# A change to a kernel

A Trainium2 kernel in raw Bass. Each change is traced through the code before it is run; then its result is given, and at the end why.

## The inputs

From the reference program:

~~~python
kernel_name = 'mk_decoder_preln_d1_seqx_r4_6ab490'
~~~

The reference program's inputs, by name, type and shape:

~~~text
x: float32 [8, 256, 512]
ctx_2048: float32 [8, 256, 512]
L0_attn_w_qkv: float32 [1536, 512]
L0_attn_w_out: float32 [512, 512]
L0_xattn_encoding: float32 [2, 1, 1, 512, 16]
L0_xattn_Wq: float32 [256, 256]
L0_xattn_bq: float32 [256]
L0_xattn_Wk: float32 [256, 256]
L0_xattn_bk: float32 [256]
L0_xattn_Wv: float32 [256, 256]
L0_xattn_bv: float32 [256]
L0_xattn_Wm: float32 [256, 256]
L0_xattn_bm: float32 [256]
L0_ffn_Wg: float32 [16, 512]
L0_ffn_W1: float32 [16, 352, 512]
L0_ffn_W3: float32 [16, 352, 512]
L0_ffn_W2: float32 [16, 512, 352]
L0_ffn_Ws1: float32 [704, 512]
L0_ffn_Ws3: float32 [704, 512]
L0_ffn_Ws2: float32 [512, 704]
~~~

## The kernel

This version passes the check below. Parts that the changes do not touch are left out, as marked.

~~~python
import numpy as np
import concourse.bass as bass
from concourse import mybir
from contextlib import ExitStack
P = 128
B, S, D = 8, 256, 512
T = B * S
NT = T // P
H = 16
G = 512
DC = D // P
HD = D // H
CH = S
CC = CH // P
XHD = CH // H
E, GR, EG = 16, 4, 4
# ... lines 17 to 19 left out
I = 352
IC = (I + P - 1) // P
IP = IC * P
I_ROWS = [min(P, I - c * P) for c in range(IC)]
EW = 2 * DC * I
WC = EW + IC * D
PIECES = [(c * 2 * I, 2 * I) for c in range(DC)] + [(EW + n * IC * D // 2, IC * D // 2) for n in range(2)]
NP = len(PIECES)
MAX_TILES = T * TOPK // P + E
TILES = 2 * ((MAX_TILES + 1) // 2) + 4
# ... lines 30 to 38 left out
QB, PB, PR = 96, 96, 97
F32 = mybir.dt.float32
F16 = mybir.dt.float16
# ... lines 42 to 47 left out
    def __init__(self, engine, sem, per_round=0, turn=0):
        self.engine, self.sem, self.n = engine, sem, 0
# ... lines 50 to 56 left out
def split_product(nc, out, lhs, rhs, chunks):
    last = None
    for c in range(chunks):
        for n, (a, b) in enumerate(PRODUCTS):
            last = nc.tensor.matmul(out, lhs(a, c), rhs(b, c), start=(c == 0 and n == 0),
                                    stop=(c == chunks - 1 and n == len(PRODUCTS) - 1))
    return last
def layer_norm(nc, name, x_sb, xn, ident, rows=None, source=None, before=lambda block: None, after=lambda block: None):
    with ExitStack() as ctx:
        sb = lambda n, s, d: ctx.enter_context(nc.sbuf_tensor(f"{name}_{n}", s, d))
        sem = lambda n: ctx.enter_context(nc.semaphore(f"{name}_{n}"))
# ... lines 68 to 73 left out
        turned = ctx.enter_context(nc.psum_tensor(f"{name}_turned", [P, 4, 2, DC, P], F16))
# ... lines 75 to 78 left out
        block = ctx.enter_context(nc.Block())
        @block.sync
        def _(sp):
            if source is not None:
                for q in range(4):
                    sp.dma_start(x_sb[:, 4 * q:4 * q + 4, :],
                                 source[4 * q:4 * q + 4].rearrange("t p d -> p t d")).then_inc(loaded[q], 16)
        before(block)
        @block.vector
        def _(dve):
# ... lines 89 to 105 left out
            def keep_rows(t):
                dve.wait_ge(low_ready, t + 1)
                nc.vector.tensor_copy(rows[:, t, :, :], pair[:, t % 4, :, :]).then_inc(row_kept, 1)
# ... lines 109 to 121 left out
        def _(act):
            act.wait_ge(moments_ready, 1)
            nc.scalar.activation(std[:, :], std[:, :], ACT.Sqrt).then_inc(std_ready, 1)
            def keep(t):
                act.wait_ge(turn_ready, t + 1)
                nc.scalar.activation(
                    xn[:, :, :, t * P:(t + 1) * P].rearrange("p h c n -> p (h c) n"),
                    turned[:, t % 4, :, :, :].rearrange("p h c n -> p (h c) n"), ACT.Copy).then_inc(stored, 1)
            for t in range(NT):
                act.wait_ge(norm_ready, t + 1)
                if t >= 4:
                    act.wait_ge(turn_ready, t - 3)
                    if rows is not None:
                        act.wait_ge(row_kept, t - 3)
                nc.scalar.activation(pair[:, t % 4, 0, :], norm[:, t % 4, :], ACT.Copy).then_inc(high_ready, 1)
                if t >= 2:
                    keep(t - 2)
            keep(NT - 2)
            keep(NT - 1)
        @block.tensor
        def _(pe):
            for t in range(NT):
                pe.wait_ge(low_ready, t + 1)
                if t >= 4:
                    pe.wait_ge(stored, t - 3)
                for h in range(2):
                    for c in range(DC):
                        last = nc.tensor.transpose(turned[:, t % 4, h, c, :],
                                                   pair[:, t % 4, h, c * P:(c + 1) * P], ident[:, :])
                last.then_inc(turn_ready, 1)
        after(block)
class WeightSplit:
    def __init__(self, nc, ctx):
        self.nc = nc
        self.loaded = [ctx.enter_context(nc.semaphore(f"split_loaded{n}")) for n in range(DC + 1)]
        self.high_ready = ctx.enter_context(nc.semaphore("split_high_ready"))
        self.low_ready = ctx.enter_context(nc.semaphore("split_low_ready"))
        self.loads, self.done = [0] * (DC + 1), 0
    def __call__(self, jobs, block=None):
# ... lines 161 to 167 left out
    def programs(self, block, jobs, arrived, done):
        nc, loaded, high_ready, low_ready = self.nc, self.loaded, self.high_ready, self.low_ready
        @block.sync
        def _(sp):
            for n, (dram, raw, _pair) in enumerate(jobs):
                sp.dma_start(raw, dram).then_inc(loaded[n], 16)
        @block.scalar
        def _(act):
            for n, (_dram, raw, pair) in enumerate(jobs):
                act.wait_ge(loaded[n], arrived[n])
                nc.scalar.activation(pair[0], raw, ACT.Copy).then_inc(high_ready, 1)
        @block.gpsimd
        def _(pool):
            for n, (_dram, raw, pair) in enumerate(jobs):
                pool.wait_ge(high_ready, done + n + 1)
                nc.gpsimd.tensor_tensor(pair[1], raw, pair[0], ALU.subtract).then_inc(low_ready, 1)
def self_attention(nc, split, x_sb, ident, x_dram, wqkv_dram, wout_dram, slot_rows, slot_outs, cleared):
    SCALE = float(HD) ** -0.5
    with ExitStack() as ctx:
        sb = lambda n, s, d: ctx.enter_context(nc.sbuf_tensor(f"sa_{n}", s, d))
        pb = lambda n, s, d: ctx.enter_context(nc.psum_tensor(f"sa_{n}", s, d))
        sem = lambda n: ctx.enter_context(nc.semaphore(f"sa_{n}"))
# ... lines 190 to 197 left out
        with ExitStack() as raws:
            raw = raws.enter_context(nc.sbuf_tensor("sa_raw", [P, DC, 3 * D], F32))
# ... lines 200 to 235 left out
            def _(pool):
                nc.gpsimd.memset(mask4[:, :, :], 0.0).then_inc(made, 1)
                nc.gpsimd.memset(mask2[:, :, :, :], 0.0).then_inc(made, 1)
                nc.gpsimd.memset(maskt[:, :, :], 0.0).then_inc(made, 1)
                nc.gpsimd.memset(identb[:, :], 0.0).then_inc(made, 1)
                nc.gpsimd.memset(ones[:, :], 1.0).then_inc(made_f, 1)
                nc.gpsimd.memset(zeros[:, :], 0.0).then_inc(made_f, 1)
                pool.wait_ge(made, 4)
                nc.gpsimd.affine_select(out=mask4[:, :, :], in_=mask4[:, :, :], compare_op=ALU.is_ge, fill=MASKED,
                                        base=0, pattern=[[0, 4], [-1, P]], channel_multiplier=1).then_inc(made_f, 1)
                nc.gpsimd.affine_select(out=mask2[:, :, 1, :], in_=mask2[:, :, 1, :], compare_op=ALU.is_ge, fill=MASKED,
                                        base=0, pattern=[[0, 2], [-1, P]], channel_multiplier=1).then_inc(made_f, 1)
                nc.gpsimd.affine_select(out=maskt[:, 0:3:2, :], in_=maskt[:, 0:3:2, :], compare_op=ALU.is_ge, fill=MASKED,
                                        base=0, pattern=[[0, 2], [1, P]], channel_multiplier=-1).then_inc(made_f, 1)
                nc.gpsimd.affine_select(out=identb[:, :], in_=identb[:, :], compare_op=ALU.not_equal, fill=1.0,
                                        base=0, pattern=[[-1, P]], channel_multiplier=1).then_inc(made_f, 1)
            @block.vector
            def _(dve):
                nc.vector.memset(ks[PB:PR, :, :], 1.0).then_inc(made_f, 1)
        block = ctx.enter_context(nc.Block())
        @block.tensor
        def _(pe):
            with pe.Fori(0, T // G) as g:
                def unit(u, lhs, rhs):
                    pe.wait_ge(proj_free, UNITS * g + u + 1)
                    split_product(nc, proj[:, u % 2, :], lhs, rhs, DC).then_inc(proj_done, 1)
# ... lines 262 to 268 left out
                for bb in range(2):
                    for hq in range(4):
                        for part in range(3):
# ... lines 272 to 279 left out
                            for k in range(heads):
                                h = 4 * hq + (2 * (part - 1) if part else 0) + k
                                last = nc.tensor.matmul(bank[:, k * keys:(k + 1) * keys],
# ... lines 283 to 285 left out
                            last.then_inc(score_done, 1)
# ... lines 287 to 290 left out
                for t in range(4):
                    last = nc.tensor.transpose(mtp[:, t * P:(t + 1) * P], nm[:, t, :], ident[:, :])
                last.then_inc(mt_done, 1)
                def transposed_scores(p):
# ... lines 295 to 297 left out
                    for i in range(2):
# ... lines 299 to 304 left out
                        last = nc.tensor.matmul(bank[:, S:S + P], ks[0:PR, h, k0 + P:k0 + S],
                                                qs[0:PR, h, k0 + P:k0 + S], start=False, stop=True,
                                                skip_group_check=True)
                    last.then_inc(st_done, 1)
                def values(qd):
# ... lines 310 to 315 left out
                    for out, values_of in zip(weighed(hq), (True, False)):
                        for kt in range(2):
                            for j in range(4):
# ... lines 319 to 322 left out
                                last = nc.tensor.matmul(out[j * HD:(j + 1) * HD, cols], lhs,
# ... lines 324 to 326 left out
                    last.then_inc(pv_done, 1)
# ... lines 328 to 339 left out
        def _(dve):
            dve.sem_inc(proj_free, 2)
            dve.sem_inc(norm_done, 1)
            with dve.Fori(0, T // G) as g:
                link = Chain(dve, dve_chain, DVE_LINKS, g)
                for u in range(2 * DC):
                    dve.wait_ge(high_ready, 2 * DC * g + u + 1)
                    nc.vector.tensor_tensor(qk[:, 1, u, :], proj[:, u % 2, :], qk[:, 0, u, :],
                                            ALU.subtract).then_inc(proj_free, 1)
                for t in range(4):
                    dve.wait_ge(proj_done, UNITS * g + 2 * DC + t + 1)
# ... lines 351 to 382 left out
        def _(act):
            with act.Fori(0, T // G) as g:
                for u in range(2 * DC):
                    act.wait_ge(proj_done, UNITS * g + u + 1)
                    nc.scalar.activation(qk[:, 0, u, :], proj[:, u % 2, :], ACT.Copy).then_inc(high_ready, 1)
                act.wait_ge(mt_done, g + 1)
                nc.scalar.activation(mt[:, :], pv[0:H, 0:G // 2].bitcast(F16), ACT.Copy).then_inc(mt_ready, 1)
                def high(hq):
                    act.wait_ge(norm_done, 4 * g + hq + 2)
                    nc.scalar.activation(yt[:, 0, hq, :], yf[:, hq % 2, :], ACT.Copy).then_inc(y_high, 1)
                for p in range(PAIRS):
                    act.wait_ge(st_done, PAIRS * g + p + 1)
                    if p >= 4:
                        act.wait_ge(pv_done, 8 * g + p // 2 - 1)
                    nc.scalar.activation(pt[:, p % 4, :, 0:3 * P], sc[:, 2 * (p % 2):2 * (p % 2) + 2, 0:3 * P],
                                         ACT.Exp, scale=SCALE).then_inc(exp_done, 1)
                    if p % 4 == 3 and p > 3:
                        high(p // 4 - 1)
                high(3)
        @block.gpsimd
        def _(pool):
            with pool.Fori(0, T // G) as g:
                for hq in range(4):
                    pool.wait_ge(y_high, 4 * g + hq + 1)
                    nc.gpsimd.tensor_tensor(yt[:, 1, hq, :], yf[:, hq % 2, :], yt[:, 0, hq, :],
                                            ALU.subtract).then_inc(y_low, 1)
            pool.wait_ge(cleared, 16 * (CLEARS + 1) * T // G)
        @block.sync
        def _(sp):
            with sp.Fori(0, T // G) as g:
                for side in range(2):
                    sp.wait_ge(proj_free, UNITS * g + 2 + DC * (side + 1))
                    for part in range(2):
                        sp.dma_start(scratch[part, side * D:(side + 1) * D].rearrange("(c p) n -> p c n", p=P),
                                     qk[:, part, side * DC:(side + 1) * DC, :]).then_inc(spilled, 16)
# ... lines 418 to 433 left out
def row_moments(nc, name, x_sb, mean, rstd, beside):
    with ExitStack() as ctx:
        sb = lambda n, s, d: ctx.enter_context(nc.sbuf_tensor(f"{name}_{n}", s, d))
        sem = lambda n: ctx.enter_context(nc.semaphore(f"{name}_{n}"))
# ... lines 438 to 441 left out
        block = ctx.enter_context(nc.Block())
        beside(block)
        @block.vector
        def _(dve):
            link = Chain(dve, dve_chain)
            for t in range(NT):
                link(nc.vector.bn_stats(stats[:, t, :], x_sb[:, t, :]))
            dve.wait_ge(dve_chain, NT)
            for t in range(NT):
                link(nc.vector.bn_aggr(moments[:, t, :], stats[:, t, :]))
            dve.wait_ge(dve_chain, 2 * NT)
            nc.vector.tensor_scalar(std[:, :], moments[:, :, 1], EPS, None, ALU.add).then_inc(moments_ready, 1)
            link(nc.vector.tensor_copy(mean[:, :], moments[:, :, 0]))
            dve.wait_ge(std_ready, 1)
            nc.vector.reciprocal(rstd[:, :], std[:, :])
        @block.scalar
        def _(act):
            act.wait_ge(moments_ready, 1)
            nc.scalar.activation(std[:, :], std[:, :], ACT.Sqrt).then_inc(std_ready, 1)
def cross_attention(nc, split, x_sb, ctx_dram, enc_dram, w_dram, b_dram, bv_dram, wm_dram, bm_dram, we_dram, we_pairs):
    SCALE = float(XHD) ** -0.5
    BANKS, QUADS = 4 * H, 16
    SR, TR, VR = 2, 3, 1
# ... lines 465 to 468 left out
    with ExitStack() as ctx:
        sb = lambda n, s, d: ctx.enter_context(nc.sbuf_tensor(f"ca_{n}", s, d))
        pb = lambda n, s, d: ctx.enter_context(nc.psum_tensor(f"ca_{n}", s, d))
        sem = lambda n: ctx.enter_context(nc.semaphore(f"ca_{n}"))
# ... lines 473 to 476 left out
        with ExitStack() as raws:
            raw = raws.enter_context(nc.sbuf_tensor("ca_raw", [P, 3, CC, CH], F32))
# ... lines 479 to 507 left out
        turned = sb("turned", [P, G // 32, 32], F32)
# ... lines 509 to 529 left out
        w_loaded, w_stored = [sem(f"w_loaded{k}") for k in range(3)], [sem(f"w_stored{k}") for k in range(2)]
# ... lines 531 to 534 left out
            def _(sp):
                for f in range(2):
                    for j in range(8):
                        sp.dma_start(freq[j * XHD:(j + 1) * XHD, f, :], enc_dram[f]).then_inc(loads, 16)
                sp.dma_start(bqk[:, :], b_dram).then_inc(loads, 16)
                sp.dma_start(bm[:, :], bm_dram).then_inc(loads, 16)
                sp.dma_start(bv[:, :, :].rearrange("p h d -> p (h d)"), bv_dram).then_inc(loads, 16)
                sp.wait_ge(loads, 16 * 19)
            @block.gpsimd
            def _(pool):
                nc.gpsimd.memset(identh[:, :], 0.0).then_inc(made, 1)
                nc.gpsimd.memset(va[:, :, :, :], 1.0).then_inc(signed, 1)
                nc.gpsimd.memset(quot[:, :, :], 0.0).then_inc(signed, 1)
                pool.wait_ge(made, 1)
                nc.gpsimd.affine_select(out=identh[:, :], in_=identh[:, :], compare_op=ALU.not_equal, fill=1.0,
                                        base=0, pattern=[[-1, P]], channel_multiplier=1).then_inc(signed, 1)
                nc.gpsimd.iota(signi[:, :], pattern=[[0, 1]], base=0, channel_multiplier=1).then_inc(made, 1)
            @block.vector
            def _(dve):
                one_pair = float(np.array([1, 1], np.float16).view(np.float32)[0])
                for tile, rows, value in ((qs, PB, 0.0), (ks, PR, one_pair)):
                    nc.vector.memset(tile[4 * XHD:rows, :, :, :].rearrange("p s h n -> p (s h n)").bitcast(F32), value
                                     ).then_inc(signed, 1)
                dve.wait_ge(made, 2)
                nc.vector.tensor_scalar(signi[:, :], signi[:, :], 1, None, ALU.bitwise_and).then_inc(made, 1)
                dve.wait_ge(made, 3)
                nc.vector.tensor_scalar(sign[:, :], signi[:, :], 2.0, -1.0, ALU.mult, ALU.add).then_inc(made, 1)
                dve.wait_ge(made, 4)
                dve.wait_ge(loads, 16 * 19)
                nc.vector.tensor_scalar(freq[:, 1, :], freq[:, 1, :], sign[:, 0:1], None, ALU.mult).then_inc(made, 1)
        block = ctx.enter_context(nc.Block())
# ... lines 566 to 577 left out
        def _(pe):
            def turn(b, s, attend, maxima, projects, _pairs):
# ... lines 580 to 613 left out
                def turn_maxima():
                    pe.wait_ge(neg_ready, c + 1)
                    mtp = sc[0:H, 0, 0:G // 2].bitcast(F16)
                    for t in range(4):
                        last = nc.tensor.transpose(mtp[:, t * P:(t + 1) * P], nm[:, t, :], identh[:, :])
                    last.then_inc(mt_done, 1)
# ... lines 620 to 627 left out
                def weigh_values(qd):
# ... lines 629 to 634 left out
                    for j in range(4):
                        last = nc.tensor.matmul(pv[j * 32:(j + 1) * 32, hq % VR, :], va[:, kt, 4 * hq + j, :],
                                                pt[:, (4 * qd + j) % 8, :], start=(kt == 0),
                                                stop=(kt == 3), skip_group_check=True, tile_position=(0, j * 32))
                    last.then_inc(pv_done, 1)
# ... lines 640 to 666 left out
        def _(dve):
            dve.sem_inc(turned_out, VR)
            dve.sem_inc(res_done, 2)
            def normalise(j, c):
                nc.vector.tensor_scalar(norm[:, j, :], x_sb[:, 2 * c + j, :], mean[:, bass.ds(2 * c + j, 1)],
                                        rstd[:, bass.ds(2 * c + j, 1)], ALU.subtract, ALU.mult).then_inc(norm_ready, 1)
            for j in range(CC):
                normalise(j, 0)
            def turn(b, s, attend, maxima, projects, pairs):
# ... lines 676 to 692 left out
                def divide(hq):
# ... lines 694 to 697 left out
                    link.then_wait(nc.vector.reciprocal(rden[:, :], turned[:, :, XHD]))
# ... lines 699 to 743 left out
        def _(act):
            def split_piece(b, m):
                n = PIECES[m % NP][1]
                act.wait_ge(w_loaded[m % 3], 16 * (WP // 3 * b + m // 3 + 1))
                act.wait_ge(w_stored[m % 2], 16 * (WP // 2 * b + m // 2 + 1))
                nc.scalar.activation(wpair[:, m % 2, 0, 0:n], wraw[:, m % 3, 0:n], ACT.Copy).then_inc(w_high, 1)
            def x_high_part(j, c):
                act.wait_ge(norm_ready, 2 * c + j + 1)
                nc.scalar.activation(xn[:, 0, j, :], norm[:, j, :], ACT.Copy).then_inc(x_high, 1)
            def c_high_part(f, parity, used):
# ... lines 754 to 756 left out
                nc.scalar.activation(cx[:, parity, 0, :, :], rawc[:, :, :], ACT.Copy).then_inc(c_high, 1)
            act.sem_inc(w_stored[0], 16)
            act.sem_inc(w_stored[1], 16)
# ... lines 760 to 762 left out
            def turn(b, s, attend, maxima, projects, pairs):
# ... lines 764 to 770 left out
                def high_part(u):
# ... lines 772 to 774 left out
                    nc.scalar.activation(qk[:, 0, u, :], tf[:, u, :], ACT.Copy).then_inc(high_ready, 1)
                def y_high_part(hq):
                    act.wait_ge(norm_done, 4 * b + hq + 1)
                    nc.scalar.activation(yt[:, 0, hq, :], yf[:, hq % 2, :], ACT.Copy).then_inc(y_high, 1)
# ... lines 779 to 794 left out
                if maxima:
                    act.wait_ge(mt_done, c + 1)
                    nc.scalar.activation(mt[:, :], sc[0:H, 0, 0:G // 2].bitcast(F16), ACT.Copy).then_inc(mt_ready, 1)
# ... lines 798 to 803 left out
        def _(pool):
# ... lines 805 to 811 left out
            pool.sem_inc(w_low, 1)
# ... lines 813 to 848 left out
        def _(sp):
# ... lines 850 to 852 left out
            def load_piece(b, m):
                at, n = PIECES[m % NP]
                sp.dma_start(wraw[:, m % 3, 0:n], we_dram[2 * b + m // NP, :, at:at + n]).then_inc(w_loaded[m % 3], 16)
            def store_piece(b, m):
                at, n = PIECES[m % NP]
# ... lines 858 to 898 left out
            for k in range(2):
                sp.wait_ge(w_stored[k], 16 * (WP // 2 * B + 1))
                sp.wait_ge(w_loaded[k], 16 * (WP // 3 * B + 1))
class SharedExpert:
# ... lines 903 to 905 left out
    def __init__(self, nc, ctx, name, expert, xn, we_dram, sems, turn, beside):
        self.nc, self.xn, self.turn = nc, xn, turn
        self.units, self.tiles = turn * self.HIDDEN, turn * NT
        sb = lambda n, s, d: ctx.enter_context(nc.sbuf_tensor(f"{name}_{n}", s, d))
        pb = lambda n, s, d: ctx.enter_context(nc.psum_tensor(f"{name}_{n}", s, d))
        pair = sb("pair", [P, 2, WC], F16)
        halves = [(0, EW), (EW, WC)]
        with nc.sbuf_tensor(f"{name}_raw", [P, WC], F32) as raw:
# ... lines 914 to 920 left out
        self.ab = pb("ab", [P, 2, 2, G], F32)
# ... lines 922 to 926 left out
    def semaphores(nc, ctx):
        return [ctx.enter_context(nc.semaphore(f"sh_{n}"))
# ... lines 929 to 940 left out
    def tensor(self, pe, between=lambda g: None):
        nc = self.nc
        if self.turn == 0:
            pe.sem_inc(self.lin_done, 2)
        def hidden(g):
            for c in range(IC):
                n, rows = g * IC + c, I_ROWS[c]
                pe.wait_ge(self.lin_done, self.units + n + 1)
                for j in range(2):
                    last = split_product(nc, self.ab[0:rows, n % 2, j, :],
                                         lambda a, d: self.up[:, a, d, j, c * P:c * P + rows],
                                         lambda b, d: self.xn[:, b, d, g * G:(g + 1) * G], DC)
                last.then_inc(self.ab_done, 1)
        hidden(0)
        for g in range(self.ROUNDS):
# ... lines 956 to 959 left out
            for t in range(4):
                n = 4 * g + t
                if n >= 2:
                    pe.wait_ge(self.added, self.tiles + n - 1)
                split_product(nc, self.yp[:, n % 2, :],
                              lambda a, c: self.ht[0:I_ROWS[c], g % 2, a, c, t * P:(t + 1) * P],
                              lambda b, c: self.down[0:I_ROWS[c], b, c, :], IC).then_inc(self.y_done, 1)
    def scalar(self, act):
        nc = self.nc
        for n in range(self.HIDDEN):
            g, c, rows, k = n // IC, n % IC, I_ROWS[n % IC], n % 2
            act.wait_ge(self.ab_done, self.units + n + 1)
# ... lines 972 to 974 left out
            nc.scalar.activation(self.lin[0:rows, k, :], self.ab[0:rows, k, 1, :], ACT.Copy).then_inc(self.lin_done, 1)
            self.wait_product(act, n)
            if g >= 2:
                act.wait_ge(self.y_done, self.tiles + 4 * (g - 1))
# ... lines 979 to 992 left out
    def add(self, dve, x_sb, tile):
        dve.wait_ge(self.y_done, self.tiles + tile + 1)
        self.nc.vector.tensor_tensor(x_sb[:, tile, :], self.yp[:, tile % 2, :], x_sb[:, tile, :],
                                     ALU.add).then_inc(self.added, 1)
def route_and_share(nc, split, sems, ident, x_sb, xn, rows, route, wg_dram, we_dram, slot_rows, cleared):
    with ExitStack() as ctx:
        sb = lambda n, s, d: ctx.enter_context(nc.sbuf_tensor(f"ro_{n}", s, d))
        pb = lambda n, s, d: ctx.enter_context(nc.psum_tensor(f"ro_{n}", s, d))
        sem = lambda n: ctx.enter_context(nc.semaphore(f"ro_{n}"))
        raw = sb("raw", [P, DC, E], F32)
        wg = sb("wg", [P, 2, DC, E], F16)
        router = (wg_dram.rearrange("(c p) e -> p c e", p=P), raw[:, :, :], (wg[:, 0], wg[:, 1]))
        normalise = lambda jobs: layer_norm(nc, "fx_ln", x_sb, xn, ident, rows=rows,
                                            before=lambda block: split([router] + jobs, block))
        shared = SharedExpert(nc, ctx, "sh0", E, xn, we_dram, sems, 0, normalise)
        logits = pb("logits", [P, NT, E], F32)
        places = pb("places", [P, 2, NT, E], F32)
        lg = sb("lg", [P, NT, E], F32)
        s = sb("s", [P, NT, E], F32)
        col = sb("col", [P, NT], F32)
        gs = sb("gs", [P, NT, GR], F32)
        cmp = sb("cmp", [P, NT, E, E], BF16)
        eq = sb("eq", [P, NT, E, E], BF16)
        rank = sb("rank", [P, NT, E], F32)
        before = sb("before", [P, E, E], BF16)
        earlier = sb("earlier", [P, P], BF16)
        every = sb("every", [P, P], BF16)
        chosen = sb("chosen", [P, NT, E], F32)
        chosen16 = sb("chosen16", [P, NT, E], BF16)
        tile_base = sb("tile_base", [P, NT + 1, E], F32)
        totals = sb("totals", [P, NT, E], F32)
        counts = sb("counts", [P, E], I32)
        tiles = sb("tiles", [P, E], F32)
        ends = sb("ends", [P, E], F32)
        base = sb("base", [P, E], F32)
        ones = sb("ones", [P, E], F32)
        slot1 = sb("slot1", [P, NT, E], F32)
        top = sb("top", [P, NT, 8], F32)
        hit = sb("hit", [P, NT, E], F32)
        tile_no = sb("tile_no", [1, TILES], F32)
        passed = sb("passed", [1, TILES, E], F32)
        owner = sb("owner", [1, TILES], F32)
        packed = sb("packed", [1, TILES], F32)
# ... lines 1036 to 1038 left out
        block = ctx.enter_context(nc.Block())
        @block.gpsimd
        def _(pool):
            nc.gpsimd.memset(before[:, :, :], 1.0).then_inc(made, 1)
            nc.gpsimd.memset(earlier[:, :], 1.0).then_inc(made, 1)
            nc.gpsimd.memset(every[:, :], 1.0).then_inc(made, 1)
            nc.gpsimd.iota(tile_no[:, :], pattern=[[1, TILES]], base=0, channel_multiplier=0,
                           allow_small_or_imprecise_dtypes=True).then_inc(made, 1)
            pool.wait_ge(made, 4)
            nc.gpsimd.affine_select(out=before[:, :, :], in_=before[:, :, :], compare_op=ALU.is_gt, fill=0.0,
                                    base=0, pattern=[[1, E], [-1, E]], channel_multiplier=0).then_inc(made, 1)
            nc.gpsimd.affine_select(out=earlier[:, :], in_=earlier[:, :], compare_op=ALU.is_gt, fill=0.0,
                                    base=0, pattern=[[1, P]], channel_multiplier=-1).then_inc(made, 1)
            sends = [(t, k) for t in range(NT) for k in range(TOPK)]
            for n in range(shared.by_pool):
                shared.product(pool, nc.gpsimd, n)
                shared.low_part(pool, nc.gpsimd, n)
            pool.wait_ge(routed, 1)
            for t, k in sends:
                nc.gpsimd.indirect_dma_start(
                    out=slot_rows, out_offset=bass.IndirectOffsetOnAxis(ap=route["index"][:, t, k:k + 1], axis=0),
                    in_=rows[:, t, :, :].rearrange("p h d -> p (h d)"), in_offset=None).then_inc(sent, 16)
            pool.wait_ge(sent, 16 * len(sends))
        @block.tensor
        def _(pe):
            for t in range(NT):
                last = split_product(nc, logits[:, t, :], lambda a, c: xn[:, a, c, t * P:(t + 1) * P],
                                     lambda b, c: wg[:, b, c, :], DC)
            last.then_inc(logits_ready, 1)
            def between(g):
                if g != 0:
                    return
                pe.wait_ge(masks_ready, 1)
                flat = chosen16[:, :, :].rearrange("p t e -> p (t e)")
                nc.tensor.matmul(places[:, 0, :, :].rearrange("p t e -> p (t e)"), earlier[:, :], flat,
                                 start=True, stop=True)
                nc.tensor.matmul(places[:, 1, :, :].rearrange("p t e -> p (t e)"), every[:, :], flat,
                                 start=True, stop=True).then_inc(placed, 1)
            shared.tensor(pe, between)
        @block.vector
        def _(dve):
# ... lines 1080 to 1084 left out
            bc = col[:, :].rearrange("p (t o) -> p t o", o=1).to_broadcast([P, NT, E])
# ... lines 1086 to 1110 left out
            ranks(lg[:, :, :], E)
# ... lines 1112 to 1121 left out
            step(nc.vector.tensor_copy(tiles[:, :], counts[:, :]))
            step(nc.vector.tensor_scalar(tiles[:, :], tiles[:, :], 1.0, None, ALU.max))
            step(nc.vector.tensor_tensor_scan(ends[:, :], ones[:, :], tiles[:, :], 0.0, ALU.mult, ALU.add))
            step(nc.vector.tensor_tensor(base[:, :], ends[:, :], tiles[:, :], ALU.subtract))
            step(nc.vector.tensor_scalar(base[:, :], base[:, :], float(P), 1.0, ALU.mult, ALU.add))
            step(nc.vector.tensor_tensor(slot1[:, :, :], places[:, 0, :, :], tile_base[:, 0:NT, :], ALU.add))
            step(nc.vector.tensor_tensor(slot1[:, :, :], slot1[:, :, :],
                                         base[:, :].rearrange("p (o e) -> p o e", o=1).to_broadcast([P, NT, E]), ALU.add))
            step(nc.vector.tensor_tensor(slot1[:, :, :], slot1[:, :, :], chosen[:, :, :], ALU.mult))
            for t in range(NT):
                link(nc.vector.max(top[:, t, :], slot1[:, t, :]))
            dve.wait_ge(chain, link.n)
            step(nc.vector.tensor_scalar(route["index"][:, :, :], top[:, :, 0:TOPK], -1.0, None, ALU.add))
            nc.vector.memset(hit[:, :, :], 0.0).then_inc(routed, 1)
            for t in range(4):
                shared.add(dve, x_sb, t)
            dve.wait_ge(routed, 1)
            for k in range(TOPK):
                tk = top[:, :, k:k + 1].to_broadcast([P, NT, E])
                step(nc.vector.tensor_tensor(hit[:, :, :], slot1[:, :, :], tk, ALU.is_equal))
                step(nc.vector.tensor_tensor(hit[:, :, :], hit[:, :, :], s[:, :, :], ALU.mult))
                step(nc.vector.reduce_sum(route["weight"][:, :, k], hit[:, :, :], AX.X))
            step(nc.vector.tensor_copy(route["ends"][:, :], ends[0:1, :]))
            step(nc.vector.tensor_tensor(
                passed[:, :, :], tile_no[:, :].rearrange("p (t o) -> p t o", o=1).to_broadcast([1, TILES, E]),
                ends[0:1, :].rearrange("p (o e) -> p o e", o=1).to_broadcast([1, TILES, E]), ALU.is_ge))
            step(nc.vector.reduce_sum(owner[:, :], passed[:, :, :], AX.X))
            step(nc.vector.tensor_scalar(owner[:, :], owner[:, :], float(E - 1), None, ALU.min))
            step(nc.vector.scalar_tensor_tensor(packed[:, 0:TILES - 2], owner[:, 2:TILES], float(OWNER),
                                                owner[:, 1:TILES - 1], ALU.mult, ALU.add))
            step(nc.vector.scalar_tensor_tensor(packed[:, 0:TILES - 2], packed[:, 0:TILES - 2], float(OWNER),
                                                owner[:, 0:TILES - 2], ALU.mult, ALU.add))
            step(nc.vector.tensor_copy(route["owners"][:, 0:TILES - 2], packed[:, 0:TILES - 2]))
            step(nc.vector.tensor_scalar(route["pairs"][:, :], ends[0:1, E - 1:E], 1.0, None, ALU.add))
            step(nc.vector.tensor_scalar(route["pairs"][:, :], route["pairs"][:, :], 1, None, ALU.arith_shift_right))
            for g in range(1, shared.ROUNDS):
                for n in range(g * IC + IC, min(g * IC + 2 * IC, shared.HIDDEN)):
                    shared.product(dve, nc.vector, n)
                    shared.low_part(dve, nc.vector, n)
                for t in range(4 * g, 4 * g + 4):
                    shared.add(dve, x_sb, t)
        @block.scalar
        def _(act):
            act.wait_ge(shifted, 1)
# ... lines 1166 to 1171 stand in the diff
        sem = lambda n: ctx.enter_context(nc.semaphore(f"re_{n}"))
# ... lines 1173 to 1180 stand in the diff
        ht = sb("ht", [P, 2, 2 * IC, P], F16)
# ... lines 1182 to 1194 stand in the diff
        def turns(engine):
# ... lines 1196 to 1240 stand in the diff
                pe.wait_ge(h_low, tile + 1)
                pe.wait_ge(ht_ready, tile + 1)
                for h in range(2):
                    for c in range(IC):
                        last = nc.tensor.transpose(ht_ps[0:I_ROWS[c], h * IC + c, :],
                                                   hp[:, s, h, c * P:c * P + I_ROWS[c]], ident[:, :])
                last.then_inc(h_turned, 1)
            def output(s, slot, tile):
                pe.wait_ge(ht_ready, tile + 2)
                pe.wait_ge(ys_ready, tile + 1)
                split_product(
                    nc, yp[:, s, :], lambda a, c: ht[0:I_ROWS[c], s, a * IC + c, :],
                    lambda b, c: down[0:I_ROWS[c], bass.ds(slot, 1), b, c, :].rearrange("p o d -> p (o d)"), IC
                ).then_inc(y_done, 1)
# ... lines 1255 to 1296 stand in the diff
                    act.wait_ge(ab_done, tile + 1)
# ... lines 1298 to 1305 stand in the diff
        @block.vector
        def _(dve):
            dve.sem_inc(ht_ready, 1)
            dve.sem_inc(ys_ready, 2)
            for s in range(2):
                dve.sem_inc(y_stored[s], 16)
            nc.vector.memset(ht_ps[:, :, :].rearrange("p c n -> p (c n)").bitcast(F32), 0.0).then_inc(clean, 1)
            n = turns(dve)
            with dve.Fori(0, n) as i:
                for s in range(2):
                    tile = 2 * i + s
                    dve.wait_ge(gate_ready, tile + 1)
                    nc.vector.tensor_tensor(hf[:, s, :], ab[:, s, 1, 0:I], gate[:, s, :], ALU.mult).then_inc(h_ready, 1)
                    dve.wait_ge(h_high, tile + 1)
                    nc.vector.tensor_tensor(hp[:, s, 1, :], hf[:, s, :], hp[:, s, 0, :], ALU.subtract).then_inc(h_low, 1)
                    dve.wait_ge(h_turned, tile + 1)
                    dve.wait_ge(y_done, tile + 1)
                    nc.vector.tensor_copy(ht[:, s, :, :], ht_ps[:, 0:2 * IC, :]).then_inc(ht_ready, 1)
                    dve.wait_ge(y_done, tile + 3)
                    dve.wait_ge(y_stored[s], 16 * i + 16)
                    nc.vector.tensor_copy(ys[:, s, :], yp[:, s, :]).then_inc(ys_ready, 1)
# ... lines 1327 to 1333 stand in the diff
    with ExitStack() as ctx:
        sb = lambda n, s, d: ctx.enter_context(nc.sbuf_tensor(f"co_{n}", s, d))
        sem = lambda n: ctx.enter_context(nc.semaphore(f"co_{n}"))
        shared = SharedExpert(nc, ctx, "sh1", E + 1, xn, we_dram, sems, 1, routed)
        yg = sb("yg", [P, RING, D], F32)
        fetched = [sem(f"fetched{r}") for r in range(RING)]
        used, ready, stored = sem("used"), sem("ready"), sem("stored")
        fetches = [(t, k) for t in range(NT) for k in range(TOPK)]
        block = ctx.enter_context(nc.Block())
        @block.gpsimd
        def _(pool):
            for m, (t, k) in enumerate(fetches):
                if m >= RING:
                    pool.wait_ge(used, m - RING + 1)
                nc.gpsimd.indirect_dma_start(
                    out=yg[:, m % RING, :], out_offset=None, in_=slot_outs,
                    in_offset=bass.IndirectOffsetOnAxis(ap=route["index"][:, t, k:k + 1], axis=0)
                ).then_inc(fetched[m % RING], 16)
        @block.tensor
        def _(pe):
            shared.tensor(pe)
        @block.scalar
        def _(act):
            shared.scalar(act)
        @block.vector
        def _(dve):
            def combine(count):
                for m in order[:count]:
                    t, k = fetches[m]
                    dve.wait_ge(fetched[m % RING], 16 * (m // RING + 1))
                    nc.vector.scalar_tensor_tensor(x_sb[:, t, :], yg[:, m % RING, :], route["weight"][:, t, k:k + 1],
                                                   x_sb[:, t, :], ALU.mult, ALU.add).then_inc(used, 1)
                    dve.wait_ge(used, m + 1)
                del order[:count]
            order = list(range(len(fetches)))
            for g in range(shared.ROUNDS + 1):
# ... lines 1370 to 1374 left out
                if g >= 1:
                    for t in range(4 * g - 4, 4 * g):
                        dve.wait_ge(used, len(fetches) - len(order))
                        shared.add(dve, x_sb, t)
                        dve.wait_ge(shared.added, shared.tiles + t + 1)
            combine(len(order))
        @block.sync
        def _(sp):
            for t in range(0, NT, 4):
                sp.wait_ge(used, TOPK * (t + 4))
                sp.wait_ge(shared.added, shared.tiles + t + 4)
                sp.dma_start(out_dram[t:t + 4].rearrange("t p d -> p t d"), x_sb[:, t:t + 4, :]).then_inc(stored, 16)
            sp.wait_ge(stored, 16 * (NT // 4))
def decoder_block(nc, a):
    with ExitStack() as ctx:
        sb = lambda n, s, d: ctx.enter_context(nc.sbuf_tensor(n, s, d))
        x_sb = sb("x_sb", [P, NT, D], F32)
        ident = sb("ident", [P, P], F16)
# ... lines 1393 to 1395 left out
        we_pairs = nc.dram_tensor("we_pairs", (E, P, 2, WC), F16).ap()
        slot_rows = nc.dram_tensor("slot_rows", (TILES * P, 2 * D), F16).ap()
        slot_outs = nc.dram_tensor("slot_outs", (TILES * P, D), F32).ap()
        with nc.Block() as block:
            @block.gpsimd
            def _(pool):
                nc.gpsimd.memset(ident[:, :], 0.0).then_inc(made, 1)
                pool.wait_ge(made, 1)
                nc.gpsimd.affine_select(out=ident[:, :], in_=ident[:, :], compare_op=ALU.not_equal, fill=1.0,
                                        base=0, pattern=[[-1, P]], channel_multiplier=1).then_inc(made, 1)
        self_attention(nc, split, x_sb, ident, a["x"], a["wqkv"], a["wout"], slot_rows, slot_outs, cleared)
        cross_attention(nc, split, x_sb, a["ctx"], a["enc"], a["wx"], a["bx"], a["bv"], a["wm"], a["bm"], a["we"], we_pairs)
        with ExitStack() as ffn:
            sf = lambda n, s, d: ffn.enter_context(nc.sbuf_tensor(n, s, d))
            xn = sf("fx_xn", [P, 2, DC, T], F16)
            sems = SharedExpert.semaphores(nc, ffn)
            route = {
                "index": sf("fx_index", [P, NT, TOPK], I32),
                "weight": sf("fx_weight", [P, NT, TOPK], F32),
                "owners": sf("fx_owners", [1, TILES], I32),
                "ends": sf("fx_ends", [1, E], I32),
                "pairs": sf("fx_pairs", [1, 1], I32),
            }
            with nc.sbuf_tensor("fx_rows", [P, NT, 2, D], F16) as rows:
                route_and_share(nc, split, sems, ident, x_sb, xn, rows, route, a["wg"], a["we"], slot_rows, cleared)
            combine_and_share(nc, sems, x_sb, xn, route, a["we"], slot_outs, a["out"],
                              lambda jobs: routed_experts(nc, ident, route, we_pairs, slot_rows, slot_outs, jobs))
def laid_out(inputs):
    get = lambda k: np.asarray(inputs[k])
    heads = lambda m: m.reshape(XHD, H, *m.shape[1:]).swapaxes(0, 1).reshape(CH, *m.shape[1:])
    pad = lambda m, axis: np.concatenate(
        [m, np.zeros([IP - I if n == axis else s for n, s in enumerate(m.shape)], m.dtype)], axis)
# ... lines 1428 to 1431 left out
    both = lambda routed, shared: np.concatenate([routed, shared.reshape(SH, I, D)])
    up = np.stack([both(get(f"L0_ffn_W{n}"), get(f"L0_ffn_Ws{n}")) for n in (1, 3)], 1)
    up = up.reshape(EA, 2, I, DC, P).transpose(0, 4, 3, 1, 2).reshape(EA, P, EW)
    w2s = get("L0_ffn_Ws2").T.reshape(SH, I, D)
    down = pad(np.concatenate([get("L0_ffn_W2").swapaxes(1, 2), w2s]), 1)
    down = down.reshape(EA, IC, P, D).transpose(0, 2, 1, 3).reshape(EA, P, IC * D)
    out = {
        "x": get("x").reshape(NT, P, D),
        "ctx": get("ctx_2048").reshape(NT, P, D),
# ... lines 1441 to 1452 left out
def kernel(**inputs):
# ... lines 1454 to 1459 left out
    args["out"] = nc.dram_tensor("out", (NT, P, D), F32, kind="ExternalOutput").ap()
    decoder_block(nc, args)
    r = run_bass_kernel_spmd(nc, [arrays], core_ids=[0])
    return r.results[0]["out"].reshape(B, S, D)
~~~

## The check

Each version is built for the chip and then run in the instruction-level simulator with its race detector on. The run must end, and the outputs must be finite and agree with the reference within bounds. A version can fail by a data race, a semaphore race, a deadlock, NaN or inf, wrong values, a read of memory that it has not written, or a refusal by the build. The simulator fills memory that was never written with NaN and refuses most reads of bytes that still belong to an earlier tile.

## Change 1, to the kernel above

~~~diff
--- before.py
+++ after.py
@@ -1166,6 +1166,7 @@
             nc.scalar.activation(s[:, :, :], lg[:, :, :], ACT.Exp).then_inc(exped, 1)
             shared.scalar(act)
 def routed_experts(nc, ident, route, we_pairs, slot_rows, slot_outs, jobs):
+    RING = 4
     with ExitStack() as ctx:
         sb = lambda n, s, d: ctx.enter_context(nc.sbuf_tensor(f"re_{n}", s, d))
         pb = lambda n, s, d: ctx.enter_context(nc.psum_tensor(f"re_{n}", s, d))
@@ -1173,8 +1174,7 @@
         w = sb("w", [P, 2, 2, WC], F16)
         up = w[:, :, :, 0:EW].rearrange("p s h (c j i) -> p s h c j i", c=DC, j=2)
         down = w[:, :, :, EW:WC].rearrange("p s h (c d) -> p s h c d", c=IC)
-        xr = sb("xr", [P, 2, 2 * D], F16)
-        xt = sb("xt", [P, 2, 2 * DC, P], F16)
+        xt = sb("xt", [P, RING, 2 * DC, P], F16)
         gate = sb("gate", [P, 2, I], F32)
         hf = sb("hf", [P, 2, I], F32)
         hp = sb("hp", [P, 2, 2, I], F16)
@@ -1182,13 +1182,11 @@
         ys = sb("ys", [P, 2, D], F32)
         waited = sb("waited", [P, 4], F32)
         ab = pb("ab", [P, 2, 2, G], F32)
-        xt_ps = pb("xt_ps", [P, 2 * DC, P], F16)
         ht_ps = pb("ht_ps", [P, 2 * DC, P], F16)
         yp = pb("yp", [P, 2, D], F32)
         w_loaded, jobs_loaded, jobs_done = sem("w_loaded"), sem("jobs_loaded"), sem("jobs_done")
         x_loaded, y_stored = [sem("x_loaded0"), sem("x_loaded1")], [sem("y_stored0"), sem("y_stored1")]
-        x_turned, xt_ready, ab_done, gate_ready, h_ready = (
-            sem("x_turned"), sem("xt_ready"), sem("ab_done"), sem("gate_ready"), sem("h_ready"))
+        ab_done, gate_ready, h_ready, slot_free = sem("ab_done"), sem("gate_ready"), sem("h_ready"), sem("slot_free")
         h_high, h_low, h_turned, ht_ready, y_done, ys_ready, clean = (
             sem("h_high"), sem("h_low"), sem("h_turned"), sem("ht_ready"), sem("y_done"), sem("ys_ready"), sem("clean"))
         block = ctx.enter_context(nc.Block())
@@ -1196,45 +1194,51 @@
             return engine.value_load(route["pairs"][0:1, 0:1], min_val=1, max_val=(TILES - 4) // 2)
         @block.sync
         def _(sp):
+            tiles = slot_rows.rearrange("(t p) n -> t p n", p=P)
+            def turn_rows(slot, s, tile):
+                sp.dma_start_transpose(xt[:, bass.ds(slot, 1), :, :].rearrange("p o c n -> p (o c) n"),
+                                       tiles[bass.ds(tile, 1)].rearrange("o p n -> (o p) n")).then_inc(x_loaded[s], 16)
+            for s in range(2):
+                turn_rows(s, s, s)
+            n = turns(sp)
+            with sp.Fori(0, n) as i:
+                for s in range(2):
+                    sp.wait_ge(ab_done, 2 * i + s)
+                    sp.sem_inc(slot_free, 1)
+                    turn_rows(((i + 1) & 1) * 2 + s, s, 2 * i + 2 + s)
+        @block.gpsimd
+        def _(pool):
             def load(e, slot):
-                sp.dma_start(w[:, slot, :, :], we_pairs[e]).then_inc(w_loaded, 16)
+                pool.dma_start(w[:, slot, :, :], we_pairs[e]).then_inc(w_loaded, 16)
             load(0, 0)
-            sp.wait_ge(w_loaded, 16)
+            pool.wait_ge(w_loaded, 16)
             load(1, 1)
             for dram, raw, _pair in jobs:
-                sp.dma_start(raw, dram).then_inc(jobs_loaded, 16)
-            with sp.Fori(1, E // 2) as i:
-                for k in range(2):
-                    sp.wait_ge(w_loaded, 32 * i + 16 * k)
-                    done = sp.value_load(route["ends"][0:1, bass.ds(2 * i + k - 2, 1)], min_val=0, max_val=TILES)
-                    sp.wait_ge(y_done, done + 2)
-                    load(2 * i + k, k)
-            sp.wait_ge(w_loaded, 16 * E)
-        @block.gpsimd
-        def _(pool):
+                pool.dma_start(raw, dram).then_inc(jobs_loaded, 16)
             pool.wait_ge(jobs_loaded, 16 * len(jobs))
             for n, (_dram, raw, pair) in enumerate(jobs):
                 nc.gpsimd.tensor_copy(pair[0], raw).then_inc(jobs_done, 1)
                 pool.wait_ge(jobs_done, n + 1)
                 nc.gpsimd.tensor_tensor(pair[1], raw, pair[0], ALU.subtract)
+            with pool.Fori(1, E // 2) as i:
+                for k in range(2):
+                    pool.wait_ge(w_loaded, 32 * i + 16 * k)
+                    done = pool.value_load(route["ends"][0:1, bass.ds(2 * i + k - 2, 1)], min_val=0, max_val=TILES)
+                    pool.wait_ge(y_done, done + 2)
+                    load(2 * i + k, k)
+            pool.wait_ge(w_loaded, 16 * E)
         @block.tensor
         def _(pe):
             pe.sem_inc(y_done, 2)
             pe.sem_inc(h_ready, 1)
-            def turn_rows(s, bank_free, arrived):
-                pe.wait_ge(x_loaded[s], arrived)
-                if bank_free is not None:
-                    pe.wait_ge(xt_ready, bank_free)
-                for c in range(2 * DC):
-                    last = nc.tensor.transpose(xt_ps[:, c, :], xr[:, s, c * P:(c + 1) * P], ident[:, :])
-                last.then_inc(x_turned, 1)
-            def hidden(s, slot, arrived, tile):
+            def hidden(s, slot, arrived, ring, turned, tile):
                 pe.wait_ge(w_loaded, arrived)
-                pe.wait_ge(xt_ready, tile + 1)
+                pe.wait_ge(x_loaded[s], turned)
                 pe.wait_ge(h_ready, tile)
                 for j in range(2):
                     last = split_product(
-                        nc, ab[:, s, j, 0:I], lambda a, c: xt[:, s, a * DC + c, :],
+                        nc, ab[:, s, j, 0:I],
+                        lambda a, c: xt[:, bass.ds(ring, 1), a * DC + c, :].rearrange("p o n -> p (o n)"),
                         lambda b, c: up[:, bass.ds(slot, 1), b, c, j, :].rearrange("p o i -> p (o i)"), DC)
                 last.then_inc(ab_done, 1)
             def turn_hidden(s, tile):
@@ -1255,42 +1259,31 @@
             slot_of = lambda owners, d: (owners >> (4 * d)) & 1
             arrival_of = lambda owners, d: ((owners >> (4 * d)) & (OWNER - 1)) * 16 + 16
             n = turns(pe)
-            turn_rows(0, None, 16)
             pe.wait_ge(clean, 1)
             owners = pe.value_load(route["owners"][0:1, 0:1], min_val=0, max_val=OWNER ** 3 - 1)
             first = slot_of(owners, 0)
             pe.wait_ge(w_loaded, arrival_of(owners, 0))
-            pe.wait_ge(xt_ready, 1)
+            pe.wait_ge(x_loaded[0], 16)
             for j in range(2):
                 last = split_product(
                     nc, ab[:, 0, j, 0:I], lambda a, c: xt[:, 0, a * DC + c, :],
                     lambda b, c: up[:, bass.ds(first, 1), b, c, j, :].rearrange("p o i -> p (o i)"), DC)
             last.then_inc(ab_done, 1)
-            turn_rows(1, 1, 16)
             with pe.Fori(0, n) as i:
                 owners = pe.value_load(route["owners"][0:1, bass.ds(2 * i, 1)], min_val=0, max_val=OWNER ** 3 - 1)
                 at = [slot_of(owners, d) for d in range(3)]
                 arrived = [arrival_of(owners, d) for d in (1, 2)]
                 for s in range(2):
                     tile = 2 * i + s
-                    hidden(1 - s, at[s + 1], arrived[s], tile + 1)
+                    if s == 0:
+                        hidden(1, at[1], arrived[0], (i & 1) * 2 + 1, 16 * i + 16, tile + 1)
+                    else:
+                        hidden(0, at[2], arrived[1], ((i + 1) & 1) * 2, 16 * i + 32, tile + 1)
                     turn_hidden(s, tile)
-                    turn_rows(s, tile + 2, 16 * i + 32)
                     output(s, at[s], tile)
         @block.scalar
         def _(act):
-            def load(s, tile):
-                act.dma_start(xr[:, s, :], slot_rows.rearrange("(t p) n -> t p n", p=P)[tile]
-                              ).then_inc(x_loaded[s], 16)
-            def keep_rows(s, tile):
-                act.wait_ge(x_turned, tile + 1)
-                nc.scalar.activation(xt[:, s, :, :], xt_ps[:, :, :], ACT.Copy).then_inc(xt_ready, 1)
-            load(0, 0)
-            load(1, 1)
             n = turns(act)
-            for s in range(2):
-                keep_rows(s, s)
-                load(s, s + 2)
             with act.Fori(0, n) as i:
                 for s in range(2):
                     tile = 2 * i + s
@@ -1298,8 +1291,6 @@
                     nc.scalar.activation(gate[:, s, :], ab[:, s, 0, 0:I], ACT.Silu).then_inc(gate_ready, 1)
                     act.wait_ge(h_ready, tile + 2)
                     nc.scalar.activation(hp[:, s, 0, :], hf[:, s, :], ACT.Copy).then_inc(h_high, 1)
-                    keep_rows(s, tile + 2)
-                    load(s, tile + 4)
                     act.wait_ge(ys_ready, tile + 3)
                     act.dma_start(slot_outs.rearrange("(t p) n -> t p n", p=P)[tile], ys[:, s, :]
                                   ).then_inc(y_stored[s], 16)
@@ -1327,7 +1318,7 @@
             for s in range(2):
                 dve.wait_ge(y_stored[s], 16 * n + 16)
                 nc.vector.memset(waited[:, 2 * s:2 * s + 1], 0.0)
-                dve.wait_ge(x_loaded[s], 16 * n + 32)
+                dve.wait_ge(x_loaded[s], 16 * n + 16)
                 nc.vector.memset(waited[:, 2 * s + 1:2 * s + 2], 0.0)
 def combine_and_share(nc, sems, x_sb, xn, route, we_dram, slot_outs, out_dram, routed):
     RING = 8
~~~

### Trace

1. The hunks, in order.
 - `RING = 4` is added in `routed_experts`.
 - `xr` goes, and `xt` grows from 2 to `RING` slots.
 - PSUM `xt_ps` goes. Semaphores `x_turned` and `xt_ready` go, and `slot_free` comes.
 - The sync program becomes `dma_start_transpose` from `slot_rows` into `xt`, incrementing `x_loaded[s]`. Weight and job loads (`w_loaded`, `jobs_loaded`) move to the gpsimd queue, and the weight loop follows the job splits.
 - PE loses `turn_rows`, and `hidden` takes `ring` and `turned` and waits on `x_loaded[s]`.
 - The prologue waits `x_loaded[0]` at 16, and the loop passes slots and counts.
 - ACT loses `load` and `keep_rows`.
 - The final DVE wait on `x_loaded[s]` becomes `16 * n + 16`.

2. Space. Old `xr` is 2·1024·2 = 4096 bytes and old `xt` is 2·8·128·2 = 4096 bytes per partition. New `xt` is 4·8·128·2 = 8192. SBUF does not grow. In PSUM, `ab` takes 4 banks, `ht_ps` 1 and `yp` 2. The bank of `xt_ps` is released, so there is room.

3. Is the new transpose legal? The source is F16 in DRAM, `[128, 1024]`; the destination is SBUF, `[128, 8, 128]`; the issuer is SP. The Trainium skill's page on DMA bandwidth and descriptors asks for HWDGE, a 2-byte dtype, a partition count that is a multiple of 16 and an SBUF destination with 32-byte alignment. A slot is 2048 bytes, so the slot step keeps 32-byte alignment. Column c·128+p has to land at partition p, chunk c, which is what `xt[:, slot, a * DC + c, :]` expects. How the builder folds 1024 columns into the `(o c)` dimension and takes a register-held slot is not printed, so no finding rests on it. All transposes come from SP alone, so the two-stream hazard does not arise.

4. Slot indices. The prologue puts tiles 0 and 1 in slots 0 and 1. Trip i=0 sends tiles 2 and 3 to slots 2 and 3; i=1 sends 4 and 5 to 0 and 1. PE at i=0 reads slot (0)·2+1 = 1 for tile 1 and ((0+1)&1)·2 = 2 for tile 2. At i=1 it reads 3 for tile 3 and 0 for tile 4. Producer and consumer agree.

5. Can a slot be overwritten while PE reads it? Tile 2i+2+s takes the slot of tile 2i−2+s, whose products end at `ab_done` = 2i−1+s. SP waits `sp.wait_ge(ab_done, 2 * i + s)`, one more than needed. For i=1, s=0, tile 4 goes to slot 0 after `ab_done` ≥ 2, and tile 0 was finished at 1. Slot reuse is ordered.

6. Does the same wait also show that the previous load on the same semaphore has landed? The prologue issues tile 0 with `then_inc(x_loaded[0], 16)`. In the loop, i=0, s=0 waits `ab_done` ≥ 0, which is true at once. SP then issues tile 2, also with `x_loaded[0]` += 16. No SP wait on `x_loaded` stands between them.
 So tiles 0 and 2 are in flight together on one semaphore, while PE's prologue stands at `pe.wait_ge(x_loaded[0], 16)`. That 16 is meant to be tile 0, yet tile 2's increments can contribute to it.

7. Does a later wait restore the order? For i=0, s=1, SP waits `ab_done` ≥ 1, which shows that tile 0 was used and says nothing of tile 1. Tile 3 is issued on `x_loaded[1]` with tile 1 possibly outstanding, and PE waits `x_loaded[1]` ≥ 16 for tile 1.
 For i=1, s=0, SP waits `ab_done` ≥ 2, reached after tile 1's products. Tile 2's wait (`16 * i + 32` = 32 at i=0) precedes only the third `ab_done`. Tile 4 is therefore issued on `x_loaded[0]` with tile 2 possibly outstanding. At a middle trip i=5, s=0, `ab_done` ≥ 10 shows tile 9 used, while tile 10 on `x_loaded[0]` is unproven as tile 12 is issued. To know tile 2i+s had landed, SP would need 2i+s+1, and the count is always one short.

8. Could queue order on SP close this? The Trainium skill's DMA page says that completion is not FIFO per issuing engine, and that when two DMAs in flight share one semaphore the wait can pass before the earlier one has fully landed, because each engine posts its own +1. It advises one semaphore per in-flight slot. Here there are four slots and two semaphores. `sp.sem_inc(slot_free, 1)` is waited on by nobody in the printed lines and orders nothing. The suspicion stands: a wait that different increments can meet, with `xt` read possibly before its data as a consequence.

9. Contrast with the removed code, by counts. There, `load(s, s + 2)` followed `keep_rows(s, s)`, which waited `x_turned`, which followed PE's wait on `x_loaded[s]`. At most one load per semaphore was outstanding. Removing `turn_rows` and `keep_rows` removed that chain.

10. Weight loads on gpsimd. `load(0, 0)`, a wait at 16, `load(1, 1)`, then i=1, k=0 waits 32 before load 2, and k=1 waits 48. One load is in flight at a time, so `w_loaded` is sound. Job loads share `jobs_loaded`, but the only wait is the full `16 * len(jobs)`, which needs all of them. The job splits wait on nothing of PE, so putting the weight loop after them makes no cycle. Each weight reload waits `y_done` ≥ `done + 2`, as in the removed lines.

11. ACT without `keep_rows`. `hp[:, s, 0, :]` for tile t is rewritten after `ab_done` ≥ t+1. PE issued `turn_hidden` for t−2 before `hidden(t)`, and the skill's TensorE page gives program-order completion of matmuls. No order is lost there. Bank reuse of `ab` still rests on `pe.wait_ge(h_ready, tile)`.

12. Last trip, i=n−1. PE waits 16(n−1)+32 = 16n+16 on `x_loaded[0]` for tile 2n. SP issues n+1 loads per semaphore, total 16n+16, so the count is met. DVE's final waits match it. With n at most (TILES−4)/2, the highest tile is 2n+1 ≤ TILES−3, inside `slot_rows`. No hang shows.

13. Weighing. The overlap on `x_loaded[0]` is present from the first loop trip, because `ab_done` ≥ 0 holds back nothing, and it recurs on both semaphores. It is a wait that can be satisfied by either of two DMAs, so a semaphore race is the expected first report. A data race on `xt` would follow from the same cause. The remaining uncertainty is the builder's handling of the dynamic transpose, and whether the detector treats one queue's DMAs as ordered.

Verdict before the run: it fails with a semaphore race (chance of passing: 12 in 100).

### Result

The version failed with a semaphore race.

~~~text
SemaphoreRace: PE (I-12202) waits for semaphore $223 re_x_loaded0 >= 16, which can be met by SP (I-12032) (incremented it to 16) and also by SP (I-12070) (incremented it to 32): on hardware the wait may pass after either.
~~~

## Trying a fix

Steps 6 and 7 found it: PE I-12202 is the wait `x_loaded[0]` >= 16, SP I-12032 tile 0's load and I-12070 likely tile 2's. SP needs proof that the semaphore's previous load landed; waiting on `x_loaded[s]` itself supplies it and covers `x_loaded[1]` too.

~~~diff
--- before.py
+++ after.py
@@ -1204,4 +1204,5 @@
             with sp.Fori(0, n) as i:
                 for s in range(2):
+                    sp.wait_ge(x_loaded[s], 16 * i + 16)
                     sp.wait_ge(ab_done, 2 * i + s)
                     sp.sem_inc(slot_free, 1)
~~~

Before trip i, semaphore s has had i+1 loads, so 16i+16 is its full count. The next increment then follows all those that PE's earlier wait counts. SP waits only for a load already issued, so no cycle arises; slot reuse still rests on `ab_done`, and the final 16n+16 stands. No memory is added. The remaining risk is a second fault, chiefly in the layout or register-held slot of the transpose, which the first report could hide. Chance of passing: 80 in 100.

The patched version passed the check.

The pass confirms the cure: each new load now follows the full count of earlier ones on its semaphore. The transposes, the four slots and the moved weight loads stay; given up is the overlap of two loads on one semaphore. The try's "likely" for I-12070 is an inference from program order. The pass shows no second fault in the simulator; the patched version was not run on a chip.

## Why change 1 failed

Where several DMAs share a semaphore and a `>=` wait counts only some of them, an increment that the wait does not count is harmless only when it is ordered after that wait or after the increments that the wait counts. The Trainium skill's DMA page gives the reason: engines post their +1 independently, so a later DMA can fill an earlier one's count. Before the change, `keep_rows` stood before each `load` except the first on each semaphore and gave that order. That page reports stale reads on trn2 from this pattern, so results on a chip can be wrong; no run printed here shows this kernel reading `xt` too early there.

The trace in hindsight. The forecast before the run was right. Step 6 decided it, and step 7 extends it soundly to tile 3 and to i=5; step 8 rightly finds that queue order does not close the gap. The one more on `ab_done` that step 7 names would give the order through proof that the previous tile was used; the patch gives it through proof that the tile landed. Steps 3 and 13 left open whether the builder takes the transpose and whether one queue's DMAs count as ordered. The failing version was built and reached the race check, which did not treat the two SP DMAs as ordered; the pass shows that the transpose with its register-held slot gives values within bounds. The data race on `xt` named in step 13 was not reported.

To carry over. Where several DMAs share a semaphore and a wait counts only some of them, as in a ring deepened without more semaphores, check that every DMA that the wait does not count is ordered after that wait or after the landing of those that it counts; proof that the destination slot is free does not by itself give that order.
